# A change to a kernel

A Trainium2 kernel in raw Bass. Each change is traced through the code before it is run; then its result is given, and at the end why.

## The inputs

From the reference program:

~~~python
kernel_name = 'mk_adaln_attn_ffn_d1_seqx_r8_e214e0'
~~~

The reference program's inputs, by name, type and shape:

~~~text
x: float32 [8, 128, 512]
itok_B_0_7: int32 [8]
itok_B_0_23: int32 [8]
L0_cond_W: float32 [512, 512]
L0_cond_Wr: float32 [8, 512]
L0_cond_A: float32 [8, 16, 512]
L0_cond_B: float32 [8, 512, 16]
L0_attn_up_w: float32 [128, 512]
L0_attn_gate_w: float32 [128, 512]
L0_attn_local_point: float32 [128]
L0_attn_local_approx_output: float32 [512, 128]
L0_attn_fuse_weight: float32 [512, 128, 6]
L0_attn_discount_factor: float32 [6]
L0_attn_ffn_gate_w: float32 [1248, 512]
L0_attn_ffn_up_w: float32 [1248, 512]
L0_attn_ffn_down_w: float32 [512, 1248]
L0_cond2_W: float32 [512, 512]
L0_cond2_b: float32 [512]
L0_cond2_lora_As: float32 [32, 512, 16]
L0_cond2_lora_Bs: float32 [32, 16, 512]
L0_ffn_w1: float32 [1376, 512]
L0_ffn_w3: float32 [1376, 512]
L0_ffn_w2: float32 [512, 1376]
L0_ffn_lora_A1: float32 [16, 512]
L0_ffn_lora_B1: float32 [1376, 16]
L0_ffn_lora_A3: float32 [16, 512]
L0_ffn_lora_B3: float32 [1376, 16]
L0_ffn_lora_A2: float32 [16, 1376]
L0_ffn_lora_B2: float32 [512, 16]
~~~

## The kernel

This version passes the check below. Parts that the changes do not touch are left out, as marked.

~~~python
from contextlib import ExitStack
import concourse.bass as bass
from concourse import mybir
ALU = mybir.AluOpType
ACT = mybir.ActivationFunctionType
AX = mybir.AxisListType
F32 = mybir.dt.float32
F32R = mybir.dt.float32r
I32 = mybir.dt.int32
P = 128
BATCH, SEQ, D = 8, 128, 512
TOKENS = BATCH * SEQ
HALVES = 2
N = TOKENS // HALVES
TILES = N // P
KC = D // P
EXPERTS, RANK = 8, 16
SLOTS = 32
ORDERS = 6
THD = 2.5
F1, F2 = 1248, 1376
C1, C2 = -(-F1 // P), -(-F2 // P)
SCALING = 2.0
LANG_BIAS = 5.0
BIG = 3.0e38
P_CA = 0
P_CW = 1
P_CB = P_CW + KC
P_UP = P_CB + 1
P_GATE = P_UP + 1
P_AP = P_GATE + 1
P_F1 = P_AP + 1 + ORDERS
P_D1 = P_F1 + 2 * C1
P_W2 = P_D1 + C1
P_F2 = P_W2 + KC
P_D2 = P_F2 + 2 * C2
PIECES = P_D2 + C2
RING = 4
KS = 96
LO_A = slice(64, 96)
LO_B = slice(32, 64)
S_WR = 0
S_LP = S_WR + KC * EXPERTS
S_B2 = S_LP + 1
S_DISC = S_B2 + KC
S_REV = S_DISC + ORDERS
S_IOTA = S_REV + EXPERTS
S_MASK = S_IOTA + EXPERTS
S_ID = S_MASK + BATCH
S_COLS = S_ID + P
def build(nc, x, ids_b, slot_ids, small, pieces, lora_a, lora_b, stk13, stk2, stk_up, out):
    with ExitStack() as ctx:
        def sb(name, shape, dt=F32):
            return ctx.enter_context(nc.sbuf_tensor(name, shape, dt))
        def sem(name):
            return ctx.enter_context(nc.semaphore(name))
        X = sb("X", [P, HALVES, KC, N])
        H = sb("H", [P, HALVES, KC, 2, N], F32R)
        G = sb("G", [P, HALVES, 11, 2, N], F32R)
        WU = sb("WU", [P, 4, 2, N], F32R)
        raw = sb("raw", [P, RING, N])
        T = sb("T", [P, 8, N])
        ga_raw = sb("ga_raw", [P, BATCH * KC * RANK])
        gb_raw = sb("gb_raw", [P, D])
        sm = sb("sm", [P, S_COLS])
        idb = sb("idb", [P, BATCH], I32)
        idf = sb("idf", [P, BATCH])
        slot_i = sb("slot_i", [1, BATCH], I32)
        slot_f = sb("slot_f", [1, 3, BATCH])
        slot_ok = sb("slot_ok", [1, BATCH], I32)
        coef = sb("coef", [P, ORDERS])
        lang = sb("lang", [P, BATCH, EXPERTS])
        S13 = sb("S13", [KS, 2, D], F32R)
        S2 = sb("S2", [KS, C2 * P + D], F32R)
        SU = sb("SU", [KS, 2, 2, P], F32R)
        su_raw = sb("su_raw", [KS, 2, 2, P])
        lg = sb("lg", [P, 2, TILES, EXPERTS])
        lg2 = sb("lg2", [P, 2, TILES, EXPERTS])
        eq = sb("eq", [P, 4, TILES, EXPERTS])
        one1 = sb("one1", [P, 2, TILES, EXPERTS])
        one2 = sb("one2", [P, 2, TILES, EXPERTS])
        col = sb("col", [P, 2, 8, TILES])
        PB = [ctx.enter_context(nc.psum_tensor(f"pb{i}", [P, N], F32)) for i in range(8)]
        XS = 7
        CW = [G[:, 1, k] for k in range(KC)]
        CA, CB, UPW, GATEW = G[:, 1, 4], G[:, 0, 0], G[:, 1, 5], G[:, 1, 6]
        GATED = [G[:, 0, 1], G[:, 0, 2]]
        APW = [WU[:, m] for m in range(4)] + [G[:, 0, XS + m] for m in range(3)]
        W2 = [G[:, 0, k] for k in range(KC)]
        A2S, B2S = G[:, 0, 4], G[:, 0, 5]
        MASKED = [G[:, 1, 0], G[:, 1, 1]]
        DOWN1 = [WU[:, j] for j in range(4)] + [H[:, j // KC, j % KC] for j in range(C1 - 4)]
        DOWN2 = [WU[:, (j + 2) % 4] for j in range(4)] + [H[:, j // KC, j % KC] for j in range(C2 - 4)]
        LOGITS, LOWB, GATEST = (6, 5), (1, 6), (0, 7)
        BASE1 = ((2, 3, 7, 4), (0, 1, 2, 3))
        UPB, GATEB = (4, 6), (5, 7)
        APB = ((0, 1, 2, 3), (4, 5, 6, 7))
        PAIR = ((0, 1), (2, 3))
        DOWNB = ((4, 5, 6, 7), (0, 1, 2, 3))
        LOW2B = (4, 1)
        BASE2 = ((5, 6, 7, 0), (2, 3, 4, 5))
        MERGE = (6, 7)
        x_in = [[sem(f"x_in{h}{c}") for c in range(KC)] for h in range(HALVES)]
        small_in = sem("small_in")
        ids_in = sem("ids_in")
        slots_in = sem("slots_in")
        raw_in = [sem(f"raw_in{s}") for s in range(RING)]
        lora_a_in, lora_b_in = sem("lora_a_in"), sem("lora_b_in")
        stk_in = sem("stk_in")
        su_in = [sem("su_in0"), sem("su_in1")]
        out_done = sem("out_done")
        logits_done = sem("logits_done")
        low_done = sem("low_done")
        gates_t_done = sem("gates_t_done")
        base_done = sem("base_done")
        upgate_done = sem("upgate_done")
        order_done = sem("order_done")
        approx_done = sem("approx_done")
        f1_done, f2_done = sem("f1_done"), sem("f2_done")
        down1_done, down2_done = sem("down1_done"), sem("down2_done")
        merge_done = sem("merge_done")
        hi_w = sem("hi_w")
        hi_x = sem("hi_x")
        hi_low = sem("hi_low")
        hi_base = sem("hi_base")
        hi_term = sem("hi_term")
        hi_g1, hi_g2 = sem("hi_g1"), sem("hi_g2")
        silu1, silu2 = sem("silu1"), sem("silu2")
        hi_x1 = sem("hi_x1")
        hi_lora = sem("hi_lora")
        hi_stk = sem("hi_stk")
        hi_su = sem("hi_su")
        coef_done = sem("coef_done")
        exp_done = sem("exp_done")
        gates_copied = sem("gates_copied")
        abs_done = sem("abs_done")
        lang_done = sem("lang_done")
        slots_ok = sem("slots_ok")
        w_ready = sem("w_ready")
        x_ready = sem("x_ready")
        low_mul = sem("low_mul")
        low_ready = sem("low_ready")
        base_ready = sem("base_ready")
        logits_read = sem("logits_read")
        gap_done = sem("gap_done")
        gates_done = sem("gates_done")
        delta_done = sem("delta_done")
        term_mul = sem("term_mul")
        term_ready = sem("term_ready")
# ... lines 150 to 160 left out
        def f32(ap):
            return ap.bitcast(F32)
        def raw_slot(p):
            return raw[:, p % RING, :]
        def raw_count(p):
            return 16 * (p // RING + 1)
        def term_count(h, m):
            return 2 * (m - 1) + h + 1
        block = ctx.enter_context(nc.Block())
        @block.sync
        def _(sp):
            for c in range(KC):
                sp.dma_start(X[:, 0, c, :], x[0, c]).then_inc(x_in[0][c], 16)
                if c < RING:
                    sp.dma_start(raw_slot(c), pieces[c]).then_inc(raw_in[c], 16)
            whole = (PIECES - RING) // RING
            with sp.Fori(0, whole) as i:
                for s in range(RING):
                    sp.wait_ge(w_ready, i * RING + s + 1)
                    sp.dma_start(raw[:, s, :], pieces[i * RING + RING + s]).then_inc(raw_in[s], 16)
            for p in range(RING * (whole + 1), PIECES):
                sp.wait_ge(w_ready, p - RING + 1)
                sp.dma_start(raw_slot(p), pieces[p]).then_inc(raw_in[p % RING], 16)
            for h in range(HALVES):
                for c in range(KC):
                    sp.wait_ge(out_ready, KC * h + c + 1)
                    sp.dma_start(out[h, c], X[:, h, c, :]).then_inc(out_done, 16)
            sp.wait_ge(out_done, 16 * HALVES * KC)
        @block.gpsimd
        def _(pool):
            pool.dma_start(slot_i[:], slot_ids).then_inc(slots_in, 16)
            pool.wait_ge(slots_ok, 1)
            for b in range(BATCH):
                s = pool.value_load(slot_ok[0:1, b:b + 1], min_val=0, max_val=SLOTS - 1)
                pool.dma_start(ga_raw[:, b * KC * RANK:(b + 1) * KC * RANK], lora_a[s]).then_inc(lora_a_in, 16)
                pool.dma_start(gb_raw[b * RANK:(b + 1) * RANK, :], lora_b[s]).then_inc(lora_b_in, 16)
            for c in range(2):
                pool.dma_start(su_raw[:, c], stk_up[c]).then_inc(su_in[c], 16)
            pool.wait_ge(term_ready, 2 * (ORDERS + 1))
            pool.dma_start(T[0:KS, 4:6, :], stk13).then_inc(stk_in, 16)
            pool.wait_ge(stk_ready, 1)
            pool.dma_start(T[0:KS, 4:8, :].rearrange("p a n -> p (a n)")[:, 0:C2 * P + D], stk2).then_inc(stk_in, 16)
            for c in range(2, C2):
                pool.wait_ge(su_ready, c - 1)
                pool.dma_start(su_raw[:, c % 2], stk_up[c]).then_inc(su_in[c % 2], 16)
        @block.scalar
        def _(act):
            act.dma_start(sm[:], small).then_inc(small_in, 16)
            act.dma_start(idb[:], ids_b).then_inc(ids_in, 16)
            for c in range(KC):
                act.dma_start(X[:, 1, c, :], x[1, c]).then_inc(x_in[1][c], 16)
            def copy(o, i):
                return nc.scalar.activation(o, i, ACT.Copy)
            def x_hi(h, c):
                act.wait_ge(x_in[h][c], 16)
                copy(G[:, h, XS + c, 0, :], X[:, h, c, :]).then_inc(hi_x, 1)
            def w_hi(p, dst):
                act.wait_ge(raw_in[p % RING], raw_count(p))
                copy(dst[:, 0, :], raw_slot(p)).then_inc(hi_w, 1)
            def gate_weights(h):
                act.wait_ge(gap_done, h + 1)
                nc.scalar.activation(col[:, h, 5, :], col[:, h, 4, :], ACT.Exp).then_inc(exp_done, 1)
            def gate_low(h):
                act.wait_ge(gates_t_done, h + 1)
                if h == 1:
                    act.wait_ge(low_mul, 1)
                copy(T[:, 1, :], PB[GATEST[h]][:]).then_inc(gates_copied, 1)
                act.wait_ge(low_mul, h + 1)
                copy(GATED[h][:, 0, :], T[:, 2 + h, :]).then_inc(hi_low, 1)
            def base_hi(h, c):
                act.wait_ge(base_done, KC * h + c + 1)
                copy(H[:, h, c, 0, :], PB[BASE1[h][c]][:]).then_inc(hi_base, 1)
            x_hi(0, 0)
            w_hi(P_CA, CA)
            for c in range(1, KC):
                x_hi(0, c)
            w_hi(P_CW, CW[0])
            gate_weights(0)
            for k in range(1, KC):
                w_hi(P_CW + k, CW[k])
            w_hi(P_CB, CB)
            act.wait_ge(small_in, 16)
            nc.scalar.activation(coef[:], sm[:, S_DISC:S_DISC + ORDERS], ACT.Exp, scale=-1.0).then_inc(coef_done, 1)
            for c in range(KC):
                x_hi(1, c)
            gate_low(0)
            w_hi(P_UP, UPW)
            w_hi(P_GATE, GATEW)
            for c in range(KC):
                base_hi(0, c)
            gate_weights(1)
            act.wait_ge(coef_done, 1)
            for m in range(ORDERS + 1):
                p = P_AP + m
                act.wait_ge(raw_in[p % RING], raw_count(p))
                if m >= 4:
                    act.wait_ge(base_done, KC)
                scale = coef[:, m - 1:m] if m else 1.0
                nc.scalar.activation(APW[m][:, 0, :], raw_slot(p), ACT.Copy, scale=scale).then_inc(hi_w, 1)
            gate_low(1)
            for c in range(KC):
                base_hi(1, c)
            def term_hi(h, m):
                if m == 0:
                    act.wait_ge(upgate_done, 2 * h + 1)
                    src = PB[UPB[h]][:]
                else:
                    act.wait_ge(term_mul, term_count(h, m))
                    src = T[:, 4 + 2 * h + m % 2, :]
                copy(G[:, h, m, 0, :], src).then_inc(hi_term, 1)
            for h in range(HALVES):
                term_hi(h, 0)
                act.wait_ge(delta_done, 2 * h + 1)
                nc.scalar.activation(T[:, 2 + h, :], T[:, h, :], ACT.Abs).then_inc(abs_done, 1)
                term_hi(h, 1)
            for m in range(2, ORDERS + 1):
                for h in range(HALVES):
                    term_hi(h, m)
            def ffn_unit(c, h, done, silu, g_mul, hi_g, first):
                act.wait_ge(done, 4 * c + 2 * h + 1)
                if not first:
                    act.wait_ge(g_mul, 2 * c + h - 1)
                nc.scalar.activation(T[:, h, :], PB[PAIR[h][0]][:], ACT.Silu).then_inc(silu, 1)
                act.wait_ge(g_mul, 2 * c + h + 1)
                copy(G[:, h, c, 0, :] if isinstance(c, int) else G[:, h, bass.ds(c, 1), 0, :],
                     T[:, 2 + h, :]).then_inc(hi_g, 1)
            for c in range(2):
                for k in range(2):
                    act.wait_ge(order_done, 2 * c + k + 1)
                    w_hi(P_F1 + 2 * c + k, WU[:, 2 * c + k])
            def ffn1_body(c, par, count):
                for h in range(HALVES):
                    ffn_unit(c, h, f1_done, silu1, g_mul1, hi_g1, False if not isinstance(c, int) else c == 0)
                act.wait_ge(f1_done, 4 * c + 4)
                for k in range(2):
                    s, n = count(k)
                    act.wait_ge(raw_in[s], n)
                    copy(WU[:, 2 * par + k, 0, :], raw[:, s, :]).then_inc(hi_w, 1)
            def static_count(p0):
                return lambda k: ((p0 + k) % RING, raw_count(p0 + k))
# ... lines 301 to 309 left out
            act.wait_ge(stk_in, 16)
            copy(S13[:], T[0:KS, 4:6, :]).then_inc(hi_stk, 1)
            act.wait_ge(stk_in, 32)
            stk_flat = T[0:KS, 4:8, :].rearrange("p a n -> p (a n)")[:, 0:C2 * P + D]
            copy(S2[:], stk_flat).then_inc(hi_stk, 1)
            def x1_hi(h):
                act.wait_ge(down1_done, KC * (h + 1))
                for c in range(KC):
                    act.wait_ge(x1_done, KC * h + c + 1)
                    copy(G[:, h, XS + c, 0, :], X[:, h, c, :]).then_inc(hi_x1, 1)
# ... lines 320 to 328 left out
            def su_hi(c, s):
                if s is None:
                    s = c % 2
                act.wait_ge(su_in[s], 16 * (c // 2 + 1) if isinstance(c, int) else c)
                copy(SU[:, s], su_raw[:, s]).then_inc(hi_su, 1)
            for c in range(2):
                su_hi(c, c)
            def low_hi(h):
                act.wait_ge(low_mul, HALVES + h + 1)
                copy(MASKED[h][:, 0, :], T[:, h, :]).then_inc(hi_low, 1)
            def base2_hi(h, c):
                act.wait_ge(base_done, KC * (HALVES + h) + c + 1)
                nc.scalar.activation(H[:, h, c, 0, :], PB[BASE2[h][c]][:], ACT.Identity,
                                     bias=sm[:, S_B2 + c:S_B2 + c + 1]).then_inc(hi_base, 1)
            def merged_hi(c, k):
                p = P_F2 + 2 * c + k
                act.wait_ge(merged, 2 * c + k + 1)
                copy(WU[:, 2 * c + k, 0, :], raw_slot(p)).then_inc(hi_w, 1)
# ... lines 347 to 355 left out
            def ffn2_body(c, par, su_n, raw_k, first):
                if su_n is not None:
                    act.wait_ge(su_in[par], su_n)
                    act.wait_ge(merge_done, 2 * c + 2)
                    copy(SU[:, par], su_raw[:, par]).then_inc(hi_su, 1)
                for h in range(HALVES):
                    ffn_unit(c, h, f2_done, silu2, g_mul2, hi_g2, first)
                act.wait_ge(f2_done, 4 * c + 4)
                for k in range(2):
                    act.wait_ge(merged, 2 * c + 4 + k + 1)
                    copy(WU[:, 2 * par + k, 0, :], raw[:, raw_k(k), :]).then_inc(hi_w, 1)
            def ring2(par):
                return lambda k: (P_F2 + 2 * (par + 2) + k) % RING
# ... lines 369 to 375 left out
            for j in range(4, C2):
                act.wait_ge(merged, 2 * C2 + j + 1)
                copy(DOWN2[j][:, 0, :], raw_slot(P_D2 + j)).then_inc(hi_w, 1)
        @block.vector
        def _(dve):
            steps = [0]
            def step(ins):
                steps[0] += 1
                ins.then_inc(dve_step, 1)
                dve.wait_ge(dve_step, steps[0])
            V = nc.vector
            def lo(dst, full, hi):
                return V.tensor_tensor(dst, full, f32(hi), ALU.subtract)
            def x_lo(h, c):
                dve.wait_ge(hi_x, KC * h + c + 1)
                lo(G[:, h, XS + c, 1, :], X[:, h, c, :], G[:, h, XS + c, 0, :]).then_inc(x_ready, 1)
            def w_lo(p, dst):
                dve.wait_ge(hi_w, p + 1)
                lo(dst[:, 1, :], raw_slot(p), dst[:, 0, :]).then_inc(w_ready, 1)
            def small_col(a, n=1):
                return sm[:, a:a + n]
            full4 = [P, TILES, EXPERTS]
            def over_e(ap):
                return ap.unsqueeze(2).to_broadcast(full4)
            rev = small_col(S_REV, EXPERTS).unsqueeze(1).to_broadcast(full4)
            def first_max(h, logits, m, k, one):
                step(V.tensor_reduce(col[:, h, m, :], logits, AX.X, ALU.max))
                step(V.tensor_tensor(eq[:, 2 * h, :, :], logits, over_e(col[:, h, m, :]), ALU.is_equal))
                step(V.tensor_tensor(eq[:, 2 * h + 1, :, :], eq[:, 2 * h, :, :], rev, ALU.mult))
                step(V.tensor_reduce(col[:, h, k, :], eq[:, 2 * h + 1, :, :], AX.X, ALU.max))
                step(V.tensor_tensor(one, rev, over_e(col[:, h, k, :]), ALU.is_equal))
            def route(h):
                dve.wait_ge(logits_done, h + 1)
                ps = PB[LOGITS[h]][:, 0:TILES * EXPERTS].rearrange("p (t e) -> p t e", t=TILES)
                V.scalar_tensor_tensor(lg[:, h], lang[:, TILES * h:TILES * (h + 1), :], LANG_BIAS, ps,
                                       ALU.mult, ALU.add).then_inc(logits_read, 1)
                dve.wait_ge(logits_read, h + 1)
                first_max(h, lg[:, h], 0, 1, one1[:, h])
                step(V.scalar_tensor_tensor(lg2[:, h], one1[:, h], -BIG, lg[:, h], ALU.mult, ALU.add))
                first_max(h, lg2[:, h], 2, 3, one2[:, h])
                V.tensor_tensor(col[:, h, 4, :], col[:, h, 2, :], col[:, h, 0, :], ALU.subtract).then_inc(gap_done, 1)
            def gates(h):
                dve.wait_ge(exp_done, h + 1)
                step(V.tensor_scalar(col[:, h, 6, :], col[:, h, 5, :], 1.0, 1.0 / SCALING, ALU.add, ALU.mult))
                step(V.reciprocal(col[:, h, 6, :], col[:, h, 6, :]))
                step(V.tensor_tensor(col[:, h, 7, :], col[:, h, 5, :], col[:, h, 6, :], ALU.mult))
                step(V.tensor_tensor(one1[:, h], one1[:, h], over_e(col[:, h, 6, :]), ALU.mult))
                step(V.tensor_tensor(one2[:, h], one2[:, h], over_e(col[:, h, 7, :]), ALU.mult))
                step(V.tensor_tensor(one1[:, h], one1[:, h], one2[:, h], ALU.add))
                if h == 1:
                    dve.wait_ge(gates_t_done, 1)
                V.tensor_copy(T[:, 0, :].rearrange("p (a r) -> p a r", r=RANK),
                              one1[:, h].rearrange("p t e -> p (t e)").unsqueeze(2)
                              .to_broadcast([P, TILES * EXPERTS, RANK])).then_inc(gates_done, 1)
            def gate_low(h):
                dve.wait_ge(low_done, h + 1)
                dve.wait_ge(gates_copied, h + 1)
                V.tensor_tensor(T[:, 2 + h, :], PB[LOWB[h]][:], T[:, 1, :], ALU.mult).then_inc(low_mul, 1)
                dve.wait_ge(hi_low, h + 1)
                lo(GATED[h][:, 1, :], T[:, 2 + h, :], GATED[h][:, 0, :]).then_inc(low_ready, 1)
            def base_lo(h, c):
                dve.wait_ge(hi_base, KC * h + c + 1)
                lo(H[:, h, c, 1, :], PB[BASE1[h][c]][:], H[:, h, c, 0, :]).then_inc(base_ready, 1)
            x_lo(0, 0)
            w_lo(P_CA, CA)
            dve.wait_ge(small_in, 16)
            dve.wait_ge(ids_in, 16)
            step(V.tensor_copy(idf[:], idb[:]))
            V.tensor_tensor(lang[:], sm[:, S_IOTA:S_IOTA + EXPERTS].unsqueeze(1).to_broadcast([P, BATCH, EXPERTS]),
                            idf[:].unsqueeze(2).to_broadcast([P, BATCH, EXPERTS]), ALU.is_equal).then_inc(lang_done, 1)
            dve.wait_ge(lang_done, 1)
            for c in range(1, KC):
                x_lo(0, c)
            w_lo(P_CW, CW[0])
            route(0)
            for k in range(1, KC):
                w_lo(P_CW + k, CW[k])
            w_lo(P_CB, CB)
            gates(0)
            for c in range(KC):
                x_lo(1, c)
            gate_low(0)
            dve.wait_ge(slots_in, 16)
            step(V.tensor_copy(slot_f[:, 0, :], slot_i[:]))
            step(V.tensor_scalar(slot_f[:, 1, :], slot_f[:, 0, :], 0.0, float(SLOTS), ALU.is_lt, ALU.mult))
            step(V.tensor_tensor(slot_f[:, 2, :], slot_f[:, 0, :], slot_f[:, 1, :], ALU.add))
            V.tensor_scalar(slot_ok[:], slot_f[:, 2, :], 0.0, SLOTS - 1.0, ALU.max, ALU.min).then_inc(slots_ok, 1)
            w_lo(P_UP, UPW)
            w_lo(P_GATE, GATEW)
            for c in range(KC):
                base_lo(0, c)
            route(1)
            gates(1)
            dve.wait_ge(coef_done, 1)
            for m in range(ORDERS + 1):
                p = P_AP + m
                dve.wait_ge(hi_w, p + 1)
                if m == 0:
                    lo(APW[m][:, 1, :], raw_slot(p), APW[m][:, 0, :]).then_inc(w_ready, 1)
                else:
                    V.scalar_tensor_tensor(APW[m][:, 1, :], raw_slot(p), coef[:, m - 1:m], f32(APW[m][:, 0, :]),
                                           ALU.mult, ALU.subtract).then_inc(w_ready, 1)
            gate_low(1)
            for c in range(KC):
                base_lo(1, c)
            def term(h, m):
                q = T[:, 4 + 2 * h + m % 2, :]
                if m == 1:
                    a, b = PB[UPB[h]][:], T[:, h, :]
                else:
                    a, b = T[:, 4 + 2 * h + (m - 1) % 2, :], T[:, 2 + h if m == 5 else h, :]
                    dve.wait_ge(term_mul, term_count(h, m - 1))
                V.tensor_tensor(q, a, b, ALU.mult).then_inc(term_mul, 1)
            lows = [0]
            def term_lo(h, m):
                lows[0] += 1
                dve.wait_ge(hi_term, lows[0])
                src = T[:, 4 + 2 * h + m % 2, :] if m else PB[UPB[h]][:]
                lo(G[:, h, m, 1, :], src, G[:, h, m, 0, :]).then_inc(term_ready, 1)
            for h in range(HALVES):
                term_lo(h, 0)
                dve.wait_ge(upgate_done, 2 * h + 2)
                V.tensor_scalar(T[:, h, :], PB[GATEB[h]][:], small_col(S_LP), None, ALU.subtract).then_inc(delta_done, 1)
                dve.wait_ge(delta_done, 2 * h + 1)
                term(h, 1)
                dve.wait_ge(abs_done, h + 1)
                V.scalar_tensor_tensor(T[:, 2 + h, :], T[:, 2 + h, :], THD, T[:, h, :], ALU.is_le,
                                       ALU.mult).then_inc(delta_done, 1)
                term_lo(h, 1)
            for m in range(2, ORDERS + 1):
                for h in range(HALVES):
                    if m == 5:
                        dve.wait_ge(delta_done, 2 * h + 2)
                    term(h, m)
                for h in range(HALVES):
                    term_lo(h, m)
# ... lines 512 to 514 left out
            for h in range(HALVES):
                for c in range(KC):
                    dve.wait_ge(approx_done, KC * h + c + 1)
                    V.tensor_tensor(X[:, h, c, :], PB[APB[h][c]][:], X[:, h, c, :], ALU.add).then_inc(res_added, 1)
            def ffn_unit(c, h, done, silu, g_mul, hi_g, g_ready):
                dve.wait_ge(done, 4 * c + 2 * h + 2)
                dve.wait_ge(silu, 2 * c + h + 1)
                V.tensor_tensor(T[:, 2 + h, :], PB[PAIR[h][1]][:], T[:, h, :], ALU.mult).then_inc(g_mul, 1)
                dve.wait_ge(hi_g, 2 * c + h + 1)
                g = G[:, h, c, :, :] if isinstance(c, int) else G[:, h, bass.ds(c, 1), :, :].rearrange("p a b n -> p (a b) n")
                lo(g[:, 1, :], T[:, 2 + h, :], g[:, 0, :]).then_inc(g_ready, 1)
            def split_up(n0, par, slot):
                for k in range(2):
                    dve.wait_ge(hi_w, n0 + k)
                    lo(WU[:, 2 * par + k, 1, :], raw[:, slot(k), :], WU[:, 2 * par + k, 0, :]).then_inc(w_ready, 1)
            def ffn1_body(c, par):
                for h in range(HALVES):
                    ffn_unit(c, h, f1_done, silu1, g_mul1, hi_g1, g_ready1)
                split_up(2 * c + (P_F1 + 4 + 1), par, lambda k: (P_F1 + 2 * (par + 2) + k) % RING)
# ... lines 534 to 548 left out
            def x1(h):
                for c in range(KC):
                    dve.wait_ge(down1_done, KC * h + c + 1)
                    dve.wait_ge(res_added, KC * h + c + 1)
                    V.tensor_tensor(X[:, h, c, :], PB[DOWNB[h][c]][:], X[:, h, c, :], ALU.add).then_inc(x1_done, 1)
                for c in range(KC):
                    dve.wait_ge(hi_x1, KC * h + c + 1)
                    lo(G[:, h, XS + c, 1, :], X[:, h, c, :], G[:, h, XS + c, 0, :]).then_inc(x1_ready, 1)
# ... lines 557 to 566 left out
            def su_lo(s, n):
                dve.wait_ge(hi_su, n)
                V.tensor_tensor(SU[LO_B, s], su_raw[LO_B, s], f32(SU[LO_B, s]), ALU.subtract).then_inc(su_ready, 1)
            for c in range(2):
                su_lo(c, c + 1)
            def mask_low(h):
                dve.wait_ge(low_done, HALVES + h + 1)
                mask = sm[:, S_MASK + TILES * h:S_MASK + TILES * (h + 1)].unsqueeze(2).to_broadcast([P, TILES, P])
                V.scalar_tensor_tensor(T[:, h, :].rearrange("p (t n) -> p t n", t=TILES),
                                       PB[LOW2B[h]][:].rearrange("p (t n) -> p t n", t=TILES), SCALING, mask,
                                       ALU.mult, ALU.mult).then_inc(low_mul, 1)
                dve.wait_ge(hi_low, HALVES + h + 1)
                lo(MASKED[h][:, 1, :], T[:, h, :], MASKED[h][:, 0, :]).then_inc(low_ready, 1)
            def base2_lo(h, c):
                dve.wait_ge(hi_base, KC * (HALVES + h) + c + 1)
                V.scalar_tensor_tensor(H[:, h, c, 1, :], PB[BASE2[h][c]][:], small_col(S_B2 + c), f32(H[:, h, c, 0, :]),
                                       ALU.add, ALU.subtract).then_inc(base_ready, 1)
            def merge(bank, dst, n):
                dve.wait_ge(merge_done, n)
                V.scalar_tensor_tensor(dst, PB[bank][:], SCALING, dst, ALU.mult, ALU.add).then_inc(merged, 1)
            def merge_up(c):
                for k in range(2):
                    p = P_F2 + 2 * c + k
                    dve.wait_ge(raw_in[p % RING], raw_count(p))
                    merge(MERGE[k], raw_slot(p), 2 * c + k + 1)
                for k in range(2):
                    w_lo(P_F2 + 2 * c + k, WU[:, 2 * c + k])
# ... lines 594 to 601 left out
            def ffn2_body(c, par, su, count):
                if su:
                    su_lo(par, c + 3)
                ffn_unit(c, 0, f2_done, silu2, g_mul2, hi_g2, g_ready2)
                for k in range(2):
                    s, n = count(k)
                    dve.wait_ge(raw_in[s], n)
                    merge(MERGE[k], raw[:, s, :], 2 * c + 4 + k + 1)
                ffn_unit(c, 1, f2_done, silu2, g_mul2, hi_g2, g_ready2)
                split_up(2 * c + (P_F2 + 4 + 1), par, lambda k: count(k)[0])
            def static_count(p0):
                return lambda k: ((p0 + k) % RING, raw_count(p0 + k))
# ... lines 614 to 626 left out
            for h in range(HALVES):
                for c in range(KC):
                    dve.wait_ge(down2_done, KC * h + c + 1)
                    dve.wait_ge(x1_done, KC * h + c + 1)
                    V.tensor_tensor(X[:, h, c, :], PB[DOWNB[h][c]][:], X[:, h, c, :], ALU.add).then_inc(out_ready, 1)
        @block.tensor
        def _(pe):
            def product(o, w, xx, cols, start, stop):
                pe.matmul(o, w[:, 1, cols], xx[:, 0, :], start=start, stop=False)
                pe.matmul(o, w[:, 0, cols], xx[:, 1, :], start=False, stop=False)
                return pe.matmul(o, w[:, 0, cols], xx[:, 0, :], start=False, stop=stop)
            def chunk(k):
                return slice(k * P, (k + 1) * P)
            def logits(h):
                pe.wait_ge(small_in, 16)
                for c in range(KC):
                    pe.wait_ge(x_in[h][c], 16)
                for t in range(TILES):
                    for k in range(KC):
                        mm = pe.matmul(PB[LOGITS[h]][:, t * EXPERTS:(t + 1) * EXPERTS], X[:, h, k, chunk(t)],
                                       sm[:, S_WR + k * EXPERTS:S_WR + (k + 1) * EXPERTS],
                                       start=(k == 0), stop=(k == KC - 1))
                mm.then_inc(logits_done, 1)
            def low_rank(h, w, bank, ready, n):
                for k in range(KC):
                    pe.wait_ge(ready, n + k + 1)
                    mm = product(PB[bank][:], w, G[:, h, XS + k], chunk(k), k == 0, k == KC - 1)
                mm.then_inc(low_done, 1)
            def base(h, banks, ws, p0, frees):
                for k in range(KC):
                    pe.wait_ge(w_ready, p0 + k + 1)
                    for o in range(KC):
                        if k == 0 and frees[o] is not None:
                            pe.wait_ge(*frees[o])
                        product(PB[banks[o]][:], ws[k], G[:, h, XS + k], chunk(o), k == 0, False)
            def add_low(h, banks, w, low, n):
                pe.wait_ge(low_ready, n)
                for o in range(KC):
                    product(PB[banks[o]][:], w, low, chunk(o), False, True).then_inc(base_done, 1)
            def transpose_gates(h):
                pe.wait_ge(gates_done, h + 1)
                for t in range(TILES):
                    mm = pe.transpose(PB[GATEST[h]][:, chunk(t)], T[:, 0, chunk(t)], sm[:, S_ID:S_ID + P])
                mm.then_inc(gates_t_done, 1)
            logits(0)
            pe.wait_ge(w_ready, P_CA + 1)
            low_rank(0, CA, LOWB[0], x_ready, 0)
            base(0, BASE1[0], CW, P_CW, [None] * KC)
            transpose_gates(0)
            pe.wait_ge(w_ready, P_CB + 1)
            add_low(0, BASE1[0], CB, GATED[0], 1)
            logits(1)
            pe.wait_ge(logits_read, 1)
            low_rank(1, CA, LOWB[1], x_ready, KC)
            base(1, BASE1[1], CW, P_CW, [(gates_copied, 1), (low_mul, 1), (base_ready, 1), (base_ready, 2)])
            pe.wait_ge(base_ready, 3)
            transpose_gates(1)
            add_low(1, BASE1[1], CB, GATED[1], 2)
            frees = {0: (base_ready, 4), 1: (logits_read, 2), 2: (low_mul, 2), 3: (gates_copied, 2)}
            for h in range(HALVES):
                for k in range(2):
                    pe.wait_ge(w_ready, (P_UP, P_GATE)[k] + 1)
                    pe.wait_ge(*frees[2 * h + k])
                    for c in range(KC):
                        pe.wait_ge(base_ready, KC * h + c + 1)
                        mm = product(PB[(UPB, GATEB)[k][h]][:], (UPW, GATEW)[k], H[:, h, c], chunk(c), c == 0, c == KC - 1)
                    mm.then_inc(upgate_done, 1)
            def ready_count(h, m):
                return 2 * h + m + 1 if m < 2 else 2 * m + h + 1
            for m in range(ORDERS + 1):
                pe.wait_ge(w_ready, P_AP + m + 1)
                for h in range(HALVES):
                    pe.wait_ge(term_ready, ready_count(h, m))
                    for o in range(KC):
                        if m == 0 and h == 0:
                            pe.wait_ge(base_ready, KC + o + 1)
                        if m == 0 and h == 1 and o == 0:
                            pe.wait_ge(delta_done, 3)
                            pe.wait_ge(term_mul, 2)
                            pe.wait_ge(term_ready, 3)
                        mm = product(PB[APB[h][o]][:], APW[m], G[:, h, m], chunk(o), m == 0, m == ORDERS)
                        if m == ORDERS:
                            mm.then_inc(approx_done, 1)
                if m < 4:
                    last_order = mm
                    last_order.then_inc(order_done, 1)
            def ffn_unit(c, par, h, done, g_mul, first):
                for k in range(2):
                    if not first:
                        if k == 0:
                            pe.wait_ge(g_mul, 2 * c + h - 1)
                    for d in range(KC):
                        mm = product(PB[PAIR[h][k]][:], WU[:, 2 * par + k], H[:, h, d], chunk(d), d == 0, d == KC - 1)
                    mm.then_inc(done, 1)
            def ffn1_body(c, par, first=False):
                pe.wait_ge(w_ready, 2 * c + (P_F1 + 2))
                for h in range(HALVES):
                    if first:
                        pe.wait_ge(res_added, KC * 0 + 2 * h + 2)
                    ffn_unit(c, par, h, f1_done, g_mul1, first)
# ... lines 727 to 731 left out
            def down(h, j, last, slots, p0, done, g_ready, banks):
                pe.wait_ge(w_ready, p0 + j + 1)
                pe.wait_ge(g_ready, 2 * j + h + 1)
                for o in range(KC):
                    mm = product(PB[banks[o]][:], slots[j], G[:, h, j], chunk(o), j == 0, j == last)
                    if j == last:
                        mm.then_inc(done, 1)
            pe.wait_ge(res_added, HALVES * KC)
            for j in range(C1):
# ... lines 741 to 752 left out
            def merge_up(c, par):
                pe.wait_ge(su_ready, c + 1)
                for k in range(2):
                    if isinstance(c, int) and c == 0:
                        pe.wait_ge(base_ready, HALVES * KC + k + 2)
                    else:
                        pe.wait_ge(merged, 2 * c + k - 1)
                    for d in range(KC):
                        mm = pe.matmul(PB[MERGE[k]][:, chunk(d)], S13[:, k, chunk(d)], SU[:, par, k, :], start=True, stop=True)
                    mm.then_inc(merge_done, 1)
            def merge_down(j, bank):
                pe.matmul(PB[bank][:], S2[:, chunk(j)], S2[:, C2 * P:], start=True, stop=True).then_inc(merge_done, 1)
# ... lines 765 to 771 left out
            def ffn2_body(c, par, between, first=False):
                pe.wait_ge(w_ready, 2 * c + (P_F2 + 2))
                if first:
                    pe.wait_ge(low_mul, HALVES + 2)
                ffn_unit(c, par, 0, f2_done, g_mul2, first)
                between()
                if first:
                    pe.wait_ge(base_ready, 2 * HALVES * KC)
                ffn_unit(c, par, 1, f2_done, g_mul2, first)
            ffn2_body(0, 0, lambda: merge_up(2, 0), True)
# ... lines 782 to 787 left out
                def merge_first():
                    for k in range(2):
                        pe.wait_ge(merged, 2 * (C2 - 1 + n) + k + 1)
                        merge_down(2 * n + k, MERGE[k])
                ffn2_body(C2 - 2 + n, (C2 - 2 + n) % 2, merge_first)
            def merge_next(j):
                if j < 6:
                    pe.wait_ge(g_mul2, 2 * C2 - 1)
                else:
                    pe.wait_ge(merged, 2 * C2 + j - 1)
                merge_down(j, j % 2)
# ... lines 799 to 808 left out
def kernel(**inputs):
# ... lines 810 to 812 left out
    a = {k: np.asarray(v) for k, v in inputs.items()}
    def by_chunk(w):
        return w.T.reshape(-1, P, w.shape[0]).transpose(1, 0, 2)
    def padded(w, rows):
        return np.concatenate([w, np.zeros((rows - w.shape[0],) + w.shape[1:], w.dtype)])
    xs = a["x"].reshape(HALVES, N, KC, P).transpose(0, 2, 3, 1)
    pieces = []
    pieces.append(by_chunk(a["L0_cond_A"].reshape(EXPERTS * RANK, D)).reshape(P, D))
    pieces += list(by_chunk(a["L0_cond_W"]).transpose(1, 0, 2))
    pieces.append(a["L0_cond_B"].transpose(0, 2, 1).reshape(EXPERTS * RANK, D))
    pieces.append(by_chunk(a["L0_attn_up_w"]).reshape(P, D))
    pieces.append(by_chunk(a["L0_attn_gate_w"]).reshape(P, D))
    pieces.append(a["L0_attn_local_approx_output"].T)
    pieces += list(a["L0_attn_fuse_weight"].transpose(2, 1, 0))
    def ffn(gate, up, down, chunks):
        g, u = (by_chunk(padded(w, chunks * P)).reshape(P, KC, chunks, P) for w in (gate, up))
        got = []
        for c in range(chunks):
            got += [g[:, :, c].reshape(P, D), u[:, :, c].reshape(P, D)]
        return got, list(padded(down.T, chunks * P).reshape(chunks, P, D))
# ... lines 833 to 835 left out
    pieces = np.stack(pieces)
    def stacked(w):
        return np.concatenate([padded(w, 32)] * 3)
# ... lines 839 to 847 left out
        np.eye(P, dtype=np.float32),
# ... lines 849 to 863 left out
    for name, v in arrays.items():
        v = np.ascontiguousarray(v)
        given[f"in_{name}"] = v
        args.append(nc.dram_tensor(f"in_{name}", v.shape, mybir.dt.from_np(v.dtype), kind="ExternalInput").ap())
    args.append(nc.dram_tensor("out_x", (HALVES, KC, P, N), F32, kind="ExternalOutput").ap())
# ... lines 869 to 872 left out
~~~

## The check

Each version is built for the chip and then run in the instruction-level simulator with its race detector on. The run must end, and the outputs must be finite and agree with the reference within bounds. A version can fail by a data race, a semaphore race, a deadlock, NaN or inf, wrong values, a read of memory that it has not written, or a refusal by the build. The simulator fills memory that was never written with NaN and refuses most reads of bytes that still belong to an earlier tile.

## Change 1, to the kernel above

~~~diff
--- before.py
+++ after.py
@@ -7,6 +7,7 @@
 F32 = mybir.dt.float32
 F32R = mybir.dt.float32r
 I32 = mybir.dt.int32
+BF16 = mybir.dt.bfloat16
 P = 128
 BATCH, SEQ, D = 8, 128, 512
 TOKENS = BATCH * SEQ
@@ -23,9 +24,9 @@
 SCALING = 2.0
 LANG_BIAS = 5.0
 BIG = 3.0e38
-P_CA = 0
-P_CW = 1
-P_CB = P_CW + KC
+P_CW = 0
+P_CA = P_CW + KC
+P_CB = P_CA + 1
 P_UP = P_CB + 1
 P_GATE = P_UP + 1
 P_AP = P_GATE + 1
@@ -35,6 +36,7 @@
 P_F2 = P_W2 + KC
 P_D2 = P_F2 + 2 * C2
 PIECES = P_D2 + C2
+WARM = 10
 RING = 4
 KS = 96
 LO_A = slice(64, 96)
@@ -68,6 +70,8 @@
         slot_i = sb("slot_i", [1, BATCH], I32)
         slot_f = sb("slot_f", [1, 3, BATCH])
         slot_ok = sb("slot_ok", [1, BATCH], I32)
+        WR = sb("WR", [P, KC, 2, EXPERTS], F32R)
+        warm = sb("warm", [P, N], BF16)
         coef = sb("coef", [P, ORDERS])
         lang = sb("lang", [P, BATCH, EXPERTS])
         S13 = sb("S13", [KS, 2, D], F32R)
@@ -83,16 +87,16 @@
         PB = [ctx.enter_context(nc.psum_tensor(f"pb{i}", [P, N], F32)) for i in range(8)]
         XS = 7
         CW = [G[:, 1, k] for k in range(KC)]
-        CA, CB, UPW, GATEW = G[:, 1, 4], G[:, 0, 0], G[:, 1, 5], G[:, 1, 6]
-        GATED = [G[:, 0, 1], G[:, 0, 2]]
+        CA, CB, UPW, GATEW = G[:, 1, 4], G[:, 0, 3], G[:, 1, 5], G[:, 1, 6]
+        GATED = [G[:, 0, 4], G[:, 0, 5]]
         APW = [WU[:, m] for m in range(4)] + [G[:, 0, XS + m] for m in range(3)]
         W2 = [G[:, 0, k] for k in range(KC)]
         A2S, B2S = G[:, 0, 4], G[:, 0, 5]
         MASKED = [G[:, 1, 0], G[:, 1, 1]]
         DOWN1 = [WU[:, j] for j in range(4)] + [H[:, j // KC, j % KC] for j in range(C1 - 4)]
         DOWN2 = [WU[:, (j + 2) % 4] for j in range(4)] + [H[:, j // KC, j % KC] for j in range(C2 - 4)]
-        LOGITS, LOWB, GATEST = (6, 5), (1, 6), (0, 7)
-        BASE1 = ((2, 3, 7, 4), (0, 1, 2, 3))
+        LOGITS, LOWB, GATEST = (0, 2), (1, 6), (0, 7)
+        BASE1 = ((3, 7, 4, 5), (0, 1, 2, 3))
         UPB, GATEB = (4, 6), (5, 7)
         APB = ((0, 1, 2, 3), (4, 5, 6, 7))
         PAIR = ((0, 1), (2, 3))
@@ -109,6 +113,7 @@
         stk_in = sem("stk_in")
         su_in = [sem("su_in0"), sem("su_in1")]
         out_done = sem("out_done")
+        warm_ready = sem("warm_ready")
         logits_done = sem("logits_done")
         low_done = sem("low_done")
         gates_t_done = sem("gates_t_done")
@@ -121,6 +126,7 @@
         merge_done = sem("merge_done")
         hi_w = sem("hi_w")
         hi_x = sem("hi_x")
+        hi_wr = sem("hi_wr")
         hi_low = sem("hi_low")
         hi_base = sem("hi_base")
         hi_term = sem("hi_term")
@@ -134,6 +140,7 @@
         exp_done = sem("exp_done")
         gates_copied = sem("gates_copied")
         abs_done = sem("abs_done")
+        wr_ready = sem("wr_ready")
         lang_done = sem("lang_done")
         slots_ok = sem("slots_ok")
         w_ready = sem("w_ready")
@@ -188,6 +195,7 @@
             sp.wait_ge(out_done, 16 * HALVES * KC)
         @block.gpsimd
         def _(pool):
+            pool.memset(warm[:], 0.0).then_inc(warm_ready, 1)
             pool.dma_start(slot_i[:], slot_ids).then_inc(slots_in, 16)
             pool.wait_ge(slots_ok, 1)
             for b in range(BATCH):
@@ -230,25 +238,23 @@
             def base_hi(h, c):
                 act.wait_ge(base_done, KC * h + c + 1)
                 copy(H[:, h, c, 0, :], PB[BASE1[h][c]][:]).then_inc(hi_base, 1)
-            x_hi(0, 0)
-            w_hi(P_CA, CA)
-            for c in range(1, KC):
-                x_hi(0, c)
-            w_hi(P_CW, CW[0])
-            gate_weights(0)
-            for k in range(1, KC):
-                w_hi(P_CW + k, CW[k])
-            w_hi(P_CB, CB)
             act.wait_ge(small_in, 16)
             nc.scalar.activation(coef[:], sm[:, S_DISC:S_DISC + ORDERS], ACT.Exp, scale=-1.0).then_inc(coef_done, 1)
+            copy(WR[:, :, 0, :], sm[:, S_WR:S_WR + KC * EXPERTS].rearrange("p (k e) -> p k e", k=KC)).then_inc(hi_wr, 1)
+            for c in range(KC):
+                x_hi(0, c)
+                w_hi(P_CW + c, CW[c])
+            w_hi(P_CA, CA)
             for c in range(KC):
                 x_hi(1, c)
+            w_hi(P_CB, CB)
+            gate_weights(0)
             gate_low(0)
+            gate_weights(1)
+            for c in range(KC):
+                base_hi(0, c)
             w_hi(P_UP, UPW)
             w_hi(P_GATE, GATEW)
-            for c in range(KC):
-                base_hi(0, c)
-            gate_weights(1)
             act.wait_ge(coef_done, 1)
             for m in range(ORDERS + 1):
                 p = P_AP + m
@@ -258,8 +264,6 @@
                 scale = coef[:, m - 1:m] if m else 1.0
                 nc.scalar.activation(APW[m][:, 0, :], raw_slot(p), ACT.Copy, scale=scale).then_inc(hi_w, 1)
             gate_low(1)
-            for c in range(KC):
-                base_hi(1, c)
             def term_hi(h, m):
                 if m == 0:
                     act.wait_ge(upgate_done, 2 * h + 1)
@@ -273,6 +277,9 @@
                 act.wait_ge(delta_done, 2 * h + 1)
                 nc.scalar.activation(T[:, 2 + h, :], T[:, h, :], ACT.Abs).then_inc(abs_done, 1)
                 term_hi(h, 1)
+                if h == 0:
+                    for c in range(KC):
+                        base_hi(1, c)
             for m in range(2, ORDERS + 1):
                 for h in range(HALVES):
                     term_hi(h, m)
@@ -406,9 +413,10 @@
                 step(V.tensor_tensor(one, rev, over_e(col[:, h, k, :]), ALU.is_equal))
             def route(h):
                 dve.wait_ge(logits_done, h + 1)
-                ps = PB[LOGITS[h]][:, 0:TILES * EXPERTS].rearrange("p (t e) -> p t e", t=TILES)
-                V.scalar_tensor_tensor(lg[:, h], lang[:, TILES * h:TILES * (h + 1), :], LANG_BIAS, ps,
-                                       ALU.mult, ALU.add).then_inc(logits_read, 1)
+                ps = PB[LOGITS[h]][:, 0:TILES * 2 * EXPERTS].rearrange("p (t a e) -> p t a e", t=TILES, a=2)
+                step(V.scalar_tensor_tensor(lg2[:, h], lang[:, TILES * h:TILES * (h + 1), :], LANG_BIAS, ps[:, :, 0, :],
+                                            ALU.mult, ALU.add))
+                V.tensor_tensor(lg[:, h], ps[:, :, 1, :], lg2[:, h], ALU.add).then_inc(logits_read, 1)
                 dve.wait_ge(logits_read, h + 1)
                 first_max(h, lg[:, h], 0, 1, one1[:, h])
                 step(V.scalar_tensor_tensor(lg2[:, h], one1[:, h], -BIG, lg[:, h], ALU.mult, ALU.add))
@@ -436,25 +444,29 @@
             def base_lo(h, c):
                 dve.wait_ge(hi_base, KC * h + c + 1)
                 lo(H[:, h, c, 1, :], PB[BASE1[h][c]][:], H[:, h, c, 0, :]).then_inc(base_ready, 1)
-            x_lo(0, 0)
-            w_lo(P_CA, CA)
+            for c in range(KC):
+                x_lo(0, c)
+                w_lo(P_CW + c, CW[c])
             dve.wait_ge(small_in, 16)
+            dve.wait_ge(hi_wr, 1)
+            lo(WR[:, :, 1, :], sm[:, S_WR:S_WR + KC * EXPERTS].rearrange("p (k e) -> p k e", k=KC),
+               WR[:, :, 0, :]).then_inc(wr_ready, 1)
             dve.wait_ge(ids_in, 16)
             step(V.tensor_copy(idf[:], idb[:]))
             V.tensor_tensor(lang[:], sm[:, S_IOTA:S_IOTA + EXPERTS].unsqueeze(1).to_broadcast([P, BATCH, EXPERTS]),
                             idf[:].unsqueeze(2).to_broadcast([P, BATCH, EXPERTS]), ALU.is_equal).then_inc(lang_done, 1)
             dve.wait_ge(lang_done, 1)
-            for c in range(1, KC):
-                x_lo(0, c)
-            w_lo(P_CW, CW[0])
+            w_lo(P_CA, CA)
+            for c in range(KC):
+                x_lo(1, c)
+            w_lo(P_CB, CB)
             route(0)
-            for k in range(1, KC):
-                w_lo(P_CW + k, CW[k])
-            w_lo(P_CB, CB)
             gates(0)
-            for c in range(KC):
-                x_lo(1, c)
             gate_low(0)
+            route(1)
+            for c in range(KC):
+                base_lo(0, c)
+            gates(1)
             dve.wait_ge(slots_in, 16)
             step(V.tensor_copy(slot_f[:, 0, :], slot_i[:]))
             step(V.tensor_scalar(slot_f[:, 1, :], slot_f[:, 0, :], 0.0, float(SLOTS), ALU.is_lt, ALU.mult))
@@ -462,10 +474,6 @@
             V.tensor_scalar(slot_ok[:], slot_f[:, 2, :], 0.0, SLOTS - 1.0, ALU.max, ALU.min).then_inc(slots_ok, 1)
             w_lo(P_UP, UPW)
             w_lo(P_GATE, GATEW)
-            for c in range(KC):
-                base_lo(0, c)
-            route(1)
-            gates(1)
             dve.wait_ge(coef_done, 1)
             for m in range(ORDERS + 1):
                 p = P_AP + m
@@ -476,8 +484,6 @@
                     V.scalar_tensor_tensor(APW[m][:, 1, :], raw_slot(p), coef[:, m - 1:m], f32(APW[m][:, 0, :]),
                                            ALU.mult, ALU.subtract).then_inc(w_ready, 1)
             gate_low(1)
-            for c in range(KC):
-                base_lo(1, c)
             def term(h, m):
                 q = T[:, 4 + 2 * h + m % 2, :]
                 if m == 1:
@@ -502,6 +508,9 @@
                 V.scalar_tensor_tensor(T[:, 2 + h, :], T[:, 2 + h, :], THD, T[:, h, :], ALU.is_le,
                                        ALU.mult).then_inc(delta_done, 1)
                 term_lo(h, 1)
+                if h == 0:
+                    for c in range(KC):
+                        base_lo(1, c)
             for m in range(2, ORDERS + 1):
                 for h in range(HALVES):
                     if m == 5:
@@ -638,14 +647,20 @@
             def chunk(k):
                 return slice(k * P, (k + 1) * P)
             def logits(h):
-                pe.wait_ge(small_in, 16)
-                for c in range(KC):
-                    pe.wait_ge(x_in[h][c], 16)
+                pe.wait_ge(wr_ready, 1)
+                pe.wait_ge(x_ready, KC * (h + 1))
                 for t in range(TILES):
+                    o = PB[LOGITS[h]][:, t * 2 * EXPERTS:(t + 1) * 2 * EXPERTS]
                     for k in range(KC):
-                        mm = pe.matmul(PB[LOGITS[h]][:, t * EXPERTS:(t + 1) * EXPERTS], X[:, h, k, chunk(t)],
-                                       sm[:, S_WR + k * EXPERTS:S_WR + (k + 1) * EXPERTS],
+                        xk = G[:, h, XS + k]
+                        if k:
+                            pe.matmul(o[:, 0:EXPERTS], xk[:, 1, chunk(t)], WR[:, k, 0, :],
+                                      start=False, stop=False, skip_group_check=True)
+                        mm = pe.matmul(o, xk[:, 0, chunk(t)], WR[:, k, :, :].rearrange("p a e -> p (a e)"),
                                        start=(k == 0), stop=(k == KC - 1))
+                        if k == 0:
+                            pe.matmul(o[:, 0:EXPERTS], xk[:, 1, chunk(t)], WR[:, k, 0, :],
+                                      start=False, stop=False, skip_group_check=True)
                 mm.then_inc(logits_done, 1)
             def low_rank(h, w, bank, ready, n):
                 for k in range(KC):
@@ -668,21 +683,29 @@
                 for t in range(TILES):
                     mm = pe.transpose(PB[GATEST[h]][:, chunk(t)], T[:, 0, chunk(t)], sm[:, S_ID:S_ID + P])
                 mm.then_inc(gates_t_done, 1)
+            pe.wait_ge(warm_ready, 1)
+            for _ in range(WARM):
+                pe.matmul(PB[LOGITS[1]][:], warm[:, 0:P], warm[:], start=True, stop=True)
+            def x_and_w():
+                for k in range(KC):
+                    pe.wait_ge(x_ready, k + 1)
+                    pe.wait_ge(w_ready, P_CW + k + 1)
+                    for o in range(KC):
+                        product(PB[BASE1[0][o]][:], CW[k], G[:, 0, XS + k], chunk(o), k == 0, False)
+            x_and_w()
             logits(0)
             pe.wait_ge(w_ready, P_CA + 1)
             low_rank(0, CA, LOWB[0], x_ready, 0)
-            base(0, BASE1[0], CW, P_CW, [None] * KC)
+            logits(1)
+            pe.wait_ge(logits_read, 1)
             transpose_gates(0)
+            low_rank(1, CA, LOWB[1], x_ready, KC)
             pe.wait_ge(w_ready, P_CB + 1)
             add_low(0, BASE1[0], CB, GATED[0], 1)
-            logits(1)
-            pe.wait_ge(logits_read, 1)
-            low_rank(1, CA, LOWB[1], x_ready, KC)
-            base(1, BASE1[1], CW, P_CW, [(gates_copied, 1), (low_mul, 1), (base_ready, 1), (base_ready, 2)])
-            pe.wait_ge(base_ready, 3)
+            base(1, BASE1[1], CW, P_CW, [(gates_copied, 1), (low_mul, 1), (logits_read, 2), (base_ready, 1)])
+            pe.wait_ge(base_ready, 2)
             transpose_gates(1)
-            add_low(1, BASE1[1], CB, GATED[1], 2)
-            frees = {0: (base_ready, 4), 1: (logits_read, 2), 2: (low_mul, 2), 3: (gates_copied, 2)}
+            frees = {0: (base_ready, 3), 1: (base_ready, 4), 2: (low_mul, 2), 3: (gates_copied, 2)}
             for h in range(HALVES):
                 for k in range(2):
                     pe.wait_ge(w_ready, (P_UP, P_GATE)[k] + 1)
@@ -691,25 +714,24 @@
                         pe.wait_ge(base_ready, KC * h + c + 1)
                         mm = product(PB[(UPB, GATEB)[k][h]][:], (UPW, GATEW)[k], H[:, h, c], chunk(c), c == 0, c == KC - 1)
                     mm.then_inc(upgate_done, 1)
+                if h == 0:
+                    add_low(1, BASE1[1], CB, GATED[1], 2)
             def ready_count(h, m):
                 return 2 * h + m + 1 if m < 2 else 2 * m + h + 1
-            for m in range(ORDERS + 1):
+            for m, h in [(0, 0), (1, 0), (0, 1), (1, 1)] + [(m, h) for m in range(2, ORDERS + 1) for h in range(HALVES)]:
                 pe.wait_ge(w_ready, P_AP + m + 1)
-                for h in range(HALVES):
-                    pe.wait_ge(term_ready, ready_count(h, m))
-                    for o in range(KC):
-                        if m == 0 and h == 0:
-                            pe.wait_ge(base_ready, KC + o + 1)
-                        if m == 0 and h == 1 and o == 0:
-                            pe.wait_ge(delta_done, 3)
-                            pe.wait_ge(term_mul, 2)
-                            pe.wait_ge(term_ready, 3)
-                        mm = product(PB[APB[h][o]][:], APW[m], G[:, h, m], chunk(o), m == 0, m == ORDERS)
-                        if m == ORDERS:
-                            mm.then_inc(approx_done, 1)
-                if m < 4:
-                    last_order = mm
-                    last_order.then_inc(order_done, 1)
+                pe.wait_ge(term_ready, ready_count(h, m))
+                for o in range(KC):
+                    if m == 0 and h == 0:
+                        pe.wait_ge(base_ready, KC + o + 1)
+                    if m == 0 and h == 1 and o == 0:
+                        pe.wait_ge(delta_done, 3)
+                        pe.wait_ge(term_mul, 2)
+                    mm = product(PB[APB[h][o]][:], APW[m], G[:, h, m], chunk(o), m == 0, m == ORDERS)
+                    if m == ORDERS:
+                        mm.then_inc(approx_done, 1)
+                if m < 4 and h == 1:
+                    mm.then_inc(order_done, 1)
             def ffn_unit(c, par, h, done, g_mul, first):
                 for k in range(2):
                     if not first:
@@ -816,9 +838,8 @@
     def padded(w, rows):
         return np.concatenate([w, np.zeros((rows - w.shape[0],) + w.shape[1:], w.dtype)])
     xs = a["x"].reshape(HALVES, N, KC, P).transpose(0, 2, 3, 1)
-    pieces = []
+    pieces = list(by_chunk(a["L0_cond_W"]).transpose(1, 0, 2))
     pieces.append(by_chunk(a["L0_cond_A"].reshape(EXPERTS * RANK, D)).reshape(P, D))
-    pieces += list(by_chunk(a["L0_cond_W"]).transpose(1, 0, 2))
     pieces.append(a["L0_cond_B"].transpose(0, 2, 1).reshape(EXPERTS * RANK, D))
     pieces.append(by_chunk(a["L0_attn_up_w"]).reshape(P, D))
     pieces.append(by_chunk(a["L0_attn_gate_w"]).reshape(P, D))
~~~

### Trace

1. The diff, hunk by hunk.
 - Constants: `BF16`, `WARM`; `P_CW=0`, `P_CA=4`, `P_CB=5`; the host list is reordered.
 - SBUF: adds `WR` (256 B per partition) and `warm` (1024 B).
 - Views: `CB` to `G[:,0,3]`, `GATED` to `G[:,0,4]` and `G[:,0,5]`; banks `LOGITS=(0,2)`, `BASE1[0]=(3,7,4,5)`.
 - Semaphores `warm_ready`, `hi_wr`, `wr_ready`.
 - Pool: a memset of `warm`.
 - ACT and DVE: `WR` split; prologue reordered; half 1's `base_hi`/`base_lo` move after half 0's first terms.
 - `route`: sums two column groups.
 - PE: split logits, warm matmuls, `x_and_w`, new order, `add_low(1)` after half 0's up/gate, order loop flattened.

2. Pieces. The host list is now four `cond_W` chunks, then `cond_A`, then `cond_B`: indices 0..3, 4, 5, as the constants say. ACT calls `w_hi` as 0,1,2,3,4,5,UP,GATE,AP, and DVE's `w_lo` follows the same order, so `hi_w >= p + 1` names the right copy. SP loads piece 4 into slot 0 at `w_ready >= 1`, after DVE's lo of piece 0, itself after ACT's hi. Piece 5 needs 2. The ring is consistent.

3. Space: the large tiles are X 16384, H 32768, G 90112, WU 16384, raw 8192, T 16384, S2 7680; with the rest and the new 1280 the sum is about 204548 B, against roughly 208 KiB (212992). It fits.

4. Warm matmuls. Pool writes all of `warm`, and PE waits `warm_ready >= 1`. Operands are bf16 128x128 and 128x512, into bank 2 with `start=True`. Bank 2's next writer is `logits(1)` on the same engine, starting afresh. Nothing reads the warm result.

5. Are the split logits summed properly? `WR[:,k]` is 16 contiguous columns, hi then lo. For t, `o` is columns 16t..16t+15. At k=0 the hi matmul with `start=True` writes all 16, then xlo*Whi adds into 0..7, where the bits are set. At k=1..3 the lo matmul adds first and the hi one adds to all 16, the last carrying `stop`. Groups t=0..3 run one after another, so the next start clears bits of finished groups only; the Trainium skill's PSUM page says that bits are cleared, not data. `route` views the 64 columns as `(t a e)`, adds a=0 and the language bias into `lg2`, then a=1: hi*hi + lo*hi + hi*lo, missing only lo*lo, like `product`. Each DVE instruction has one PSUM input, and `step` orders `lg2`. Its later overwrite follows in the same queue after waits. `WR` hi is waited by `hi_wr`, both halves by `wr_ready`; x by `x_ready >= 4` or 8.

6. Banks on the first half. `x_and_w` waits `x_ready` k+1 and `w_ready` k+1 and opens 3,7,4,5. Before `add_low(0)` PE writes only 0 (logits), 1, 2, 0 (transpose), 6, so those partial sums survive. The transpose into bank 0 waits `logits_read >= 1`, whose increment comes after both reads.

7. `base(1)` frees: bank 0 by `gates_copied 1`, bank 1 by `low_mul 1`, bank 2 by `logits_read 2`, bank 3 by `base_ready 1` (half 0's o=0 is bank 3). Transpose 1 into bank 7 needs `base_ready 2` (o=1). Up/gate: bank 4 `base_ready 3`, bank 5 `base_ready 4`, bank 6 `low_mul 2`, bank 7 `gates_copied 2`. Each matches the last reader, ACT's read being implied by the DVE lo that follows it.

8. Is there a cycle? DVE: splits, `route(0)`, `gates(0)`, `gate_low(0)`, `route(1)`, `base_lo(0)`, `gates(1)`. ACT: splits, exp 0, `gate_low(0)`, exp 1, `base_hi(0)`. PE: logits 0, low 0, logits 1, transpose 0, low 1, `add_low(0)`. `gates(0)` needs exp 0, which needs `gap_done 1`; transpose 0 needs `gates_done 1`; `gate_low(0)` needs `low_done 1`; `add_low(0)` needs `low_ready 1`; `route(1)` needs `logits_done 2`, already issued. `base_hi(0)` follows exp 1, which needs `gap_done 2` from `route(1)`. `gates(1)` then lets transpose 1 go. Slots come later on DVE, but no PE wait so far needs Pool except `warm_ready`. No cycle.

9. Could `add_low(1)`, moved later, lose its operands? It reads CB in `G[:,0,3]`, GATED[1] in `G[:,0,5]`. Half 0's terms write `G[:,0,0]` and `G[:,0,1]` first; then ACT runs `base_hi(1,c)` up to `base_done >= 8`, signalled by `add_low(1)`. Only then come m=2..6, in `G[:,0,2..6]`. With the old CB in `G[:,0,0]` this would have clashed; the move closes it. `low_ready 2` comes from `gate_low(1)`, before the terms on both ACT and DVE, needing `gates_copied 2` from transpose 1. Half 1's terms overwrite CW only after `upgate_done 3`, and GATEW/UPW at m=5,6, after `delta_done 3`.

10. Middle cycle: PE's half 1 up/gate waits `base_ready 5..8`. DVE produces those after `term_lo(0,1)`, which needs `upgate_done 1, 2`, abs and `hi_term 2`, all from half 0. ACT then does `base_hi(1)`. PE has issued `add_low(1)` already. It flows.

11. Scratch T. `T[:,0]` is rewritten by `gates(1)` after `gates_t_done 1`, and by delta after `upgate_done 2`, behind transpose 1 in PE order (TensorE completes matmuls in program order per the Trainium skill's TensorE page). `T[:,1]` copy for half 1 waits `low_mul 1`; half 1's delta overwrites it on DVE after `gate_low(1)`'s own read, with many waits between. `T[:,2]` abs waits `delta_done 1`, after `lo` of GATED[0].

12. Order loop: pairs (m,h) = (0,0),(1,0),(0,1),(1,1) need `term_ready` 1,2,3,4, the DVE order. Later m=2: 5,6; m=6: 13,14. Banks 0..3 wait `base_ready 5..8`. Banks 4..7 start at (0,1): `term_ready 3` is now `ready_count(1,0)` itself, so dropping that line loses nothing; `delta_done 3` and `term_mul 2` cover 5, 7 and 4, 6. `order_done` still rises once per m<4, after h=1, so WU reuse holds.

13. APW[4..6] overwrite `G[:,0,7..9]` after `base_done 4`, behind logits 0, low 0 and `x_and_w` on PE. Later counts (`hi_base`, `base_ready`, `low_mul`) keep their totals.

14. Forecast. The lines left out of the engine blocks concern later phases whose counts are unchanged. No fault was found; the riskiest access is `add_low(1)`'s late read of `G[:,0,3]`/`G[:,0,5]`, closed by `base_hi(1,c)`'s `act.wait_ge(base_done, KC * h + c + 1)` before m=2. Remaining doubt is the `skip_group_check` matmuls, and near-tie routing. A pass is expected.

Verdict before the run: it passes the check (chance of passing: 86 in 100).

### Result

The version passed the check.

## Why change 1 passed

A near version failed with a data race:

~~~text
RaceCondition: Single-core race (core 0)
READ(G) without proper synchronization with prior op WRITE(G) which is DVE instruction #81, but this READ is only synchronized with DVE instructions through #80.
Prior Instruction I-970 : DVE TensorTensor wait:S[hi_term]>=1 out=[dt.float32r@G_set+512:[[22528, 128], [1, 512]]] in=[dt.float32@pb4_set:[[512, 128], [1, 512]], dt.float32@G_set:[[22528, 128], [1, 512]]] op=AluOpType.subtract  update:S[term_ready]++1
[cut]
~~~

From that version to this one:

~~~diff
--- before.py
+++ after.py
@@ -88,6 +88,6 @@
         XS = 7
         CW = [G[:, 1, k] for k in range(KC)]
-        CA, CB, UPW, GATEW = G[:, 1, 4], G[:, 0, 0], G[:, 1, 5], G[:, 1, 6]
-        GATED = [G[:, 0, 1], G[:, 0, 2]]
+        CA, CB, UPW, GATEW = G[:, 1, 4], G[:, 0, 3], G[:, 1, 5], G[:, 1, 6]
+        GATED = [G[:, 0, 4], G[:, 0, 5]]
         APW = [WU[:, m] for m in range(4)] + [G[:, 0, XS + m] for m in range(3)]
         W2 = [G[:, 0, k] for k in range(KC)]
~~~

The most fragile place is the late `add_low(1, BASE1[1], CB, GATED[1], 2)`, now issued after half 0's `upgate_done` increments. From then on `term_hi(0, 0)`, which waits only for `upgate_done` 1, and `term_lo(0, 0)` may write `G[:, 0, 0]`. The new `CB` lies in `G[:, 0, 3]` and `GATED[1]` in `G[:, 0, 5]`. Those are next rewritten by terms m=3 and m=5, which follow `base_hi(1, c)` on ACT, and that waits `base_done` up to 8, counted by `add_low(1)` itself. DVE's halves follow through `hi_term`.

The near version differs only in these views, with `CB` at `G[:, 0, 0]`. Its message names DVE I-970, a subtract writing `G_set+512` from `pb4`: `term_lo(0, 0)` writing `G[:, 0, 0, 1, :]`. The reader is not named; likely it is `add_low(1)`'s matmul on `CB`'s low half. The old `GATED[1]`, `G[:, 0, 2]`, would first be rewritten at m=2, behind the same `base_done` wait, so by the code moving `CB` is the decisive part. Before change 1 `CB` also lay there, but `add_low(1)` preceded the up and gate products, so `upgate_done` ordered the write after it. The rule, from code and message: a buffer's overwriter on another engine must wait, directly or through other waits, for its last reader to complete.

The trace in hindsight. The forecast was right. Step 9 decided it: it named the late reads and the `base_done` wait, and said of the old place "this would have clashed", which the near version's message bears out. Recounted and holding: 204548 B in step 3; banks 0, 1, 2, 0, 6 in step 6; the `base_ready` frees 1 to 4 in step 7; `term_ready` 1 to 4, 5, 6 and 13, 14 in step 12. Step 14's doubts are settled for this check: the run took the `skip_group_check` matmuls and the outputs agreed with the reference. Step 13's claim on later totals leaned partly on left-out lines. A chip run is not run.

To carry over. When a matmul is moved later past a signal that frees other writers, check each operand's buffer for writers released by that signal, and find the wait that puts the overwrite behind the moved matmul.
